# A change to a kernel

A Trainium2 kernel in raw Bass. Each change is traced through the code before it is run; then its result is given, and at the end why.

## The inputs

From the reference program:

~~~python
kernel_name = 'mk_gnn_resnorm_d4_gnn_r32_1ccc1c'
~~~

The reference program's inputs, by name, type and shape:

~~~text
x: float32 [3125, 64]
src: int32 [100000]
dst: int32 [100000]
edge_attr_2: float32 [100000, 2]
edge_attr_64: float32 [100000, 64]
L0_gnn_Wq: float32 [64, 64]
L0_gnn_bq: float32 [64]
L0_gnn_Wk: float32 [64, 64]
L0_gnn_bk: float32 [64]
L0_gnn_We: float32 [64, 64]
L0_gnn_be: float32 [64]
L0_gnn_Wv: float32 [64, 64]
L0_gnn_bv: float32 [64]
L2_gnn_attn_w: float32 [128]
L3_gnn_W_fc: float32 [64, 64]
L3_gnn_W_attn: float32 [1, 386]
L3_gnn_W_edge: float32 [2, 2]
L3_gnn_W_e2n: float32 [64, 2]
L3_gnn_W_m1: float32 [64, 64]
L3_gnn_W_m2: float32 [64, 64]
~~~

## The kernel

This version passes the check below. Parts that the changes do not touch are left out, as marked.

~~~python
import numpy as np
import concourse.bass as bass
from concourse import mybir
from contextlib import ExitStack, nullcontext
fp32, i32, u8 = mybir.dt.float32, mybir.dt.int32, mybir.dt.uint8
i8 = mybir.dt.int8
bf16, fp16, fp8 = mybir.dt.bfloat16, mybir.dt.float16, mybir.dt.float8e4
ALU, ACT, AX = mybir.AluOpType, mybir.ActivationFunctionType, mybir.AxisListType
P = 128
N, D, E = 3125, 64, 100000
H, DH = 4, 16
NT = -(-N // P)
NP = NT * P
# ... lines 14 to 18 left out
W = 64
# ... lines 20 to 31 left out
TL = G * C
UT = 16
TW = 6
QT, QW = 4, 20
UW = 88
# ... lines 37 to 40 left out
SLOTS = 7
# ... lines 42 to 44 left out
EA_AT = 96
# ... lines 46 to 54 left out
EPS = 1e-5
RT = 7
# ... lines 57 to 60 left out
def build(nc, x, src, dst, edge_attr_2, edge_attr_64, Wq, bq, Wk, bk, We, be, Wv, bv,
          attn_w, W_fc, W_attn, W_edge, W_e2n, W_m1, W_m2, out):
    ctx = ExitStack()
    with ctx:
        def sb(name, shape, dt=fp32):
            return ctx.enter_context(nc.sbuf_tensor(name, shape, dt))
        def sem(name):
            return ctx.enter_context(nc.semaphore(name))
        def dram(name, shape, dt=fp32):
            return nc.dram_tensor(name, shape, dt, kind="Internal").ap()
        def short_sem(name):
            return nc.alloc_semaphore(name=name)
        def bc(ap, axis, n):
            ap = ap.unsqueeze(axis)
            shape = list(ap.shape)
            shape[axis] = n
            return ap.to_broadcast(shape)
# ... lines 78 to 85 left out
        ident = sb("ident", [P, P])
# ... lines 87 to 98 left out
        xrow = sb("xrow", [P, NT, D])
        acc = sb("acc", [P, NP + W])
# ... lines 101 to 114 left out
        rows, tmp, total, qt = carve((NT, D + 4), (NT, D), (NT, D), (NT, D))
        kv, ea = carve((RS, C, 2 * D), (RS, C * D))
        stat = sb("stat", [P, 4, NT])
# ... lines 118 to 139 left out
        bank = [ctx.enter_context(nc.psum_tensor(f"bank{i}", [P, 512], fp32)) for i in range(8)]
# ... lines 141 to 198 left out
        with nc.Block() as block:
            @block.gpsimd
            def _(pool):
                nc.gpsimd.memset(ident[:, :], 0.0).then_inc(s_const, 1)
                nc.gpsimd.iota(iota_i[:, :], pattern=[[1, KC]], base=0, channel_multiplier=0).then_inc(s_const, 1)
                pool.wait_ge(s_const, 2)
                nc.gpsimd.affine_select(out=ident[:, :], in_=ident[:, :], compare_op=ALU.not_equal, fill=1.0,
                                        base=0, pattern=[[-1, P]], channel_multiplier=1).then_inc(s_const, 1)
                nc.gpsimd.memset(count_i[:, free_at:by_pool], 0)
            @block.sync
            def _(sp):
# ... lines 210 to 231 left out
                by_tile = "(t p) f -> p t f"
# ... lines 233 to 237 left out
            def _(act):
# ... lines 239 to 255 left out
                for k, ts in enumerate(MM0):
                    act.wait_ge(s_done, k + 1)
                    ps = bank[5 + k % 2][:, 0:len(ts) * 3 * D].rearrange("p (t n) -> p t n", n=3 * D)
                    nc.scalar.activation(tab[:, ts[0]:ts[-1] + 1, :], ps[:, :, 0:2 * D], ACT.Copy)
                    nc.scalar.activation(qt[:, ts[0]:ts[-1] + 1, :], ps[:, :, 2 * D:3 * D], ACT.Copy).then_inc(s_taken, 1)
                by_tile = "(t p) f -> p t f"
# ... lines 262 to 408 left out
        def project(tag, cols, K, rhs, evacuate, row_rep=None, beside=(lambda eng: None,) * 3):
# ... lines 410 to 416 left out
            with nc.Block() as block:
# ... lines 418 to 440 left out
                def _(act):
                    beside[1](act)
                    for k, ts in enumerate(groups):
                        act.wait_ge(turned, T + k + 1)
                        nc.scalar.activation(xT[0:D, ts[0] * P:(ts[-1] + 1) * P], bank[k % 2][0:D, 0:len(ts) * P], ACT.Copy).then_inc(copied, 1)
                    if row_rep is not None:
                        for k, (a, b) in enumerate(chunks):
                            act.wait_ge(arow, A + k + 1)
                            nc.scalar.activation(ad_row[:, a:b], bank[4 + k % 2][:, 0:b - a], ACT.Copy).then_inc(arow_out, 1)
                @block.vector
                def _(dve):
                    beside[2](dve)
                    for k, ts in enumerate(mms):
                        dve.wait_ge(done, M + k + 1)
                        ps = bank[2 + k % 2][:, 0:len(ts) * cols].rearrange("p (t n) -> p t n", n=cols)
                        evacuate(ts[0], ts[-1] + 1, ps).then_inc(taken, 1)
                    if row_rep is not None:
                        nc.vector.memset(ad_row[:, NP:NP + W], 0.0)
        def store_table(tag, pairs, way=lambda eng: nullcontext(), beside=None):
            stored = sem(f"{tag}_stored")
            with nc.Block() as block:
                @block.sync
                def _(sp):
                    with way(sp):
                        for t, view in pairs:
                            sp.dma_start(t, view).then_inc(stored, 16)
                        sp.wait_ge(stored, 16 * len(pairs))
                if beside is not None:
                    beside(block)
        by_tile = "(t p) f -> p t f"
# ... lines 471 to 509 left out
        def sweeps(eng, which=0):
# ... lines 511 to 560 left out
        cleared, q_in = short_sem("a_cleared"), short_sem("a_queries")
# ... lines 562 to 585 left out
            def _(pool):
                nj = sweeps(pool, 1)
                with pool.Fori(0, nj) as j:
                    def gather(g, s, m):
                        pool.wait_ge(idx_in[s], (j * uses(s) + m) * 16)
                        pass_on(pool)
                        for c in range(C):
                            nc.gpsimd.indirect_dma_start(
                                kv[:, s, c, :], None, kv_tab, bass.IndirectOffsetOnAxis(ap=idx[:, s, c:c + 1], axis=0)
                            ).then_inc(kv_in[s], 16)
                    each(pool, gather)
                    forget_rows(pool, kv_in, slot_free, cleared, (j + 1) * G + RS)
# ... lines 598 to 784 left out
                def _(pe):
                    with way(pe):
                        for k, ts in enumerate(groups):
                            for i, t in enumerate(ts):
                                last = nc.tensor.transpose(bank[k][:, i * M:(i + 1) * M], acc[0:M, t * P:(t + 1) * P], ident[0:M, 0:M])
                            last.then_inc(turned, 1)
                @block.vector
                def _(dve):
                    with way(dve):
                        for k, ts in enumerate(groups):
                            dve.wait_ge(turned, before + k + 1)
                            nc.vector.tensor_copy(rows[:, ts[0]:ts[-1] + 1, 0:M], bank[k][:, 0:len(ts) * M].rearrange("p (t m) -> p t m", m=M))
        var_ok, std_ok = sem("variance_ready"), sem("deviation_ready")
        norms = []
        def layernorm(tag, before, after, replicate=None):
            norms.append(tag)
            nth = len(norms)
            aux_in, aux_ok = (sem(f"{tag}_aux_in"), sem(f"{tag}_aux")) if replicate is not None else (None, None)
# ... lines 803 to 826 left out
                def _(act):
                    if replicate is not None:
                        replicate[1](act, aux_in, aux_ok)
                    act.wait_ge(var_ok, nth)
                    nc.scalar.activation(stat[:, 0, :], stat[:, 3, :], ACT.Sqrt).then_inc(std_ok, 1)
                @block.tensor
                def _(pe):
                    if replicate is not None:
                        replicate[0](pe, aux_in, aux_ok)
# ... lines 836 to 840 left out
            def _(dve):
                nc.vector.tensor_tensor(bits, count[:, 0, 0:NP].bitcast(i32), count[:, 1, 0:NP].bitcast(i32), ALU.bitwise_or)
                for h in range(2, NT):
                    dve.drain()
                    nc.vector.tensor_tensor(bits, bits, count[:, h, 0:NP].bitcast(i32), ALU.bitwise_or)
                dve.drain()
                nc.vector.tensor_reduce(small[:, 0:1], bits_u8[:, :], AX.X, ALU.max)
                dve.drain().then_inc(worst, 1)
                dve.wait_ge(worst_t, 1)
                nc.vector.tensor_reduce(sweeps_f[:, 0:1], bank[0][0:1, 0:P], AX.X, ALU.max)
                dve.drain()
                nc.vector.tensor_scalar(flag_i[:, 0:1], sweeps_f[:, 0:1], 16.0, None, ALU.is_ge)
            @block.tensor
            def _(pe):
                pe.wait_ge(worst, 1)
                nc.tensor.transpose(bank[0][0:1, 0:P], small[:, 0:1], ident[:, :]).then_inc(worst_t, 1)
# ... lines 857 to 862 left out
            def _(dve):
                with dve.If(many(dve) > 0):
                    with dve.Fori(0, G) as g:
                        nc.vector.tensor_tensor(lo_hot[:, :, :], bc(tile_lo[:, bass.ds(g, 1), :].rearrange("p g c -> p (g c)"), 2, P),
                                                bc(iota[:, :], 1, C), ALU.is_equal)
                        nc.vector.tensor_tensor(hi_hot, bc(tile_hi[:, bass.ds(g, 1), :].rearrange("p g c -> p (g c)"), 2, NT),
                                                bc(iota[:, 0:NT], 1, C), ALU.is_equal)
                        dve.drain().then_inc(gl_ok, 1)
                        dve.wait_ge(gl_used, g + 1)
                        pass_on(dve)
                    dve.wait_ge(gl_done, 1)
                    nc.vector.tensor_copy(out_deg[:, :], bank[6][:, 0:NT])
            @block.tensor
            def _(pe):
                with pe.If(many(pe) > 0):
                    nc.tensor.matmul(bank[6][:, 0:NT], zeros_b[:, :], zeros_b[:, 0:NT], start=True, stop=False, skip_group_check=True)
                    with pe.Fori(0, G) as g:
                        pe.wait_ge(gl_ok, g + 1)
                        pass_on(pe)
                        for c in range(C):
                            last = nc.tensor.matmul(bank[6][:, 0:NT], lo_hot[:, c, :], hi_hot[:, c, :], start=False, stop=False, skip_group_check=True)
                        last.then_inc(gl_used, 1)
                    nc.tensor.matmul(bank[6][:, 0:NT], zeros_b[:, :], zeros_b[:, 0:NT], start=False, stop=True, skip_group_check=True).then_inc(gl_done, 1)
# ... lines 886 to 926 left out
        with nc.Block() as block:
            @block.scalar
            def _(act):
                with act.If(many(act) < 1):
                    for h in range(NT):
                        act.drain()
                        nc.scalar.activation(bits_u8[:, :], count[:, h, 0:NP], ACT.Copy, scale=1.0 / EDGE, accum_out=out_deg[:, h:h + 1])
# ... lines 934 to 950 left out
            def _(dve):
                with dve.If(many(dve) < 1):
                    nc.vector.tensor_scalar(dis_one[:, :], dis[:, :], 1.0 / FP8_ONE, None, ALU.mult)
                    dve.drain().then_inc(x_ok, 1)
                    for k in range(3):
                        for q, ts in enumerate(HG):
# ... lines 957 to 959 left out
                            nc.vector.tensor_reduce(tmp[:, w, :], bank[m % 4][:, 0:len(ts) * 2 * D].rearrange("p (t k f) -> p t f k", k=2, f=D),
                                                    AX.X, ALU.add).then_inc(agg_used, 1)
# ... lines 962 to 964 left out
                            if k < 2:
                                into = both[(k + 1) % 2][:, w, :, :]
# ... lines 967 to 970 left out
                                nc.vector.tensor_tensor(into[:, :, 1, :], qt[:, w, :], into[:, :, 0, :], ALU.subtract).then_inc(x_ok, 1)
                            nc.vector.scalar_tensor_tensor(total[:, w, :], rows[:, w, 0:D], 1.0 / HOP_SCALE, total[:, w, :], ALU.mult, ALU.add)
        def sweep_pool(pool, table, width, into, idx_in, rows_in, slot_free, cleared, k=0):
# ... lines 974 to 984 left out
        def sweep_loads(sp, begun, slot_free, idx_in, k=0):
# ... lines 986 to 997 left out
        begun, slot_free, hot_ok, sum_ok = sem("h_begun"), sem("h_free"), sem("h_hot"), sem("h_sum")
        idx_in, rows_in = [sem(f"h_idx{s}") for s in range(NS)], [sem(f"h_rows{s}") for s in range(NS)]
        turned, stored, cleared = sem("h_turned"), sem("h_stored"), sem("h_cleared")
        def hop(k):
            with nc.Block() as block:
                @block.sync
                def _(sp):
                    with sp.If(many(sp) > 0):
                        sp.dma_start(hop_tab[k].rearrange(by_tile, p=P), qt[:, :, :]).then_inc(stored, 16)
                        sp.wait_ge(stored, 16 * (k + 1))
                        sweep_loads(sp, begun, slot_free, idx_in, k)
                @block.gpsimd
                def _(pool):
                    with pool.If(many(pool) > 0):
                        pool.wait_ge(stored, 16 * (k + 1))
                        sweep_pool(pool, hop_tab[k], D, g_edge, idx_in, rows_in, slot_free, cleared, k)
                @block.vector
                def _(dve):
                    with dve.If(many(dve) > 0):
# ... lines 1017 to 1021 left out
                        with dve.Fori(k * nj, (k + 1) * nj) as j:
# ... lines 1023 to 1025 left out
                            with dve.Fori(0, IT) as it:
                                for s in range(NS):
                                    g = it * NS + s
                                    n = j * G + g + 1
                                    nc.vector.tensor_tensor(hot[:, :, :], bc(dst_rel[:, bass.ds(g, 1), :].rearrange("p g c -> p (g c)"), 2, W),
                                                            bc(iota[:, 0:W], 1, C), ALU.is_equal).then_inc(hot_ok, 1)
                                    b = spans(dve, g)
                                    dve.wait_ge(sum_ok, n)
                                    nc.vector.tensor_tensor(acc[0:D, bass.ds(b, W)], acc[0:D, bass.ds(b, W)], bank[5][0:D, 0:W], ALU.add).then_inc(slot_free, 1)
# ... lines 1035 to 1089 left out
        e2n_rep = sb("e2n_rep", [P, 2, D])
# ... lines 1091 to 1093 left out
        att_in = sem("attn_w_loaded")
        with nc.Block() as block:
            @block.sync
            def _(sp):
                sp.dma_start(att_rep[:, :, :], attn_w.rearrange("(a k f) -> a k f", a=1, k=2).to_broadcast([P, 2, D])).then_inc(att_in, 16)
        layernorm("l1", l1_before, lambda dve: None)
        def attention(tag, table, M, edge_features, way=lambda eng: nullcontext(), prepare=(lambda eng: None,) * 3):
            begun, slot_free, cleared = sem(f"{tag}_begun"), sem(f"{tag}_free"), sem(f"{tag}_cleared")
            idx_in, rows_in = [sem(f"{tag}_idx{s}") for s in range(RS)], [sem(f"{tag}_rows{s}") for s in range(RS)]
            u_ok, added_ok, pm_ok, pm_t, nd_ok, top_rep, drop_ok, decay_ok, arg_ok, prob_ok, sum_ok = (
                sem(f"{tag}_{n}") for n in ("u", "added", "pmax", "pmaxT", "diag", "toprep", "drop", "decay", "arg", "prob", "sum"))
            with nc.Block() as block:
                @block.sync
                def _(sp):
                    with way(sp):
                        nj = sweeps(sp)
                        with sp.Fori(0, nj) as j:
                            sp.wait_ge(slot_free, j * G + RS)
                            pass_on(sp)
                            def load(g, s, m):
                                sp.wait_ge(slot_free, j * G + g + 1)
                                pass_on(sp)
                                load_idx(sp, g, s, isinstance(g, int) and g == G - 1, idx_in[s])
                            each(sp, load)
                @block.gpsimd
                def _(pool):
                    with way(pool):
                        nj = sweeps(pool)
                        with pool.Fori(0, nj) as j:
                            def gather(g, s, m):
                                pool.wait_ge(idx_in[s], (j * uses(s) + m) * 16)
                                pass_on(pool)
                                for c in range(C):
                                    nc.gpsimd.indirect_dma_start(
                                        g_edge[:, s, c, 0:D + 2], None, table, bass.IndirectOffsetOnAxis(ap=idx[:, s, c:c + 1], axis=0)
                                    ).then_inc(rows_in[s], 16)
                            each(pool, gather)
                            forget_rows(pool, rows_in, slot_free, cleared, (j + 1) * G + RS)
                @block.vector
                def _(dve):
                    with way(dve):
# ... lines 1135 to 1142 left out
                        with dve.Fori(0, nj) as j:
# ... lines 1144 to 1156 left out
                            def logits(g, s, m):
# ... lines 1158 to 1164 left out
                                nc.vector.tensor_reduce(pmax[:, p, :], logit[:, p, :, :].rearrange("p c n -> p n c"), AX.X, ALU.max).then_inc(pm_ok, 1)
                            def maxima(g, s, m):
# ... lines 1167 to 1171 left out
                                nc.vector.tensor_scalar(ndiag[:, :], ident[0:W, 0:W], nmax[:, 0:1], None, ALU.mult).then_inc(nd_ok, 1)
                            def exponents(g, s, m, b):
# ... lines 1174 to 1178 left out
                                nc.vector.tensor_tensor(arg[:, :, :], logit[:, p, :, :], bc(newtop[:, :], 1, C), ALU.subtract).then_inc(arg_ok, 1)
                                nc.vector.tensor_tensor(drop[:, :], top[:, bass.ds(b, W)], newtop[:, :], ALU.subtract).then_inc(drop_ok, 1)
                                dve.drain()
                                nc.vector.tensor_copy(top[:, bass.ds(b, W)], newtop[:, :])
                            def add_sums(g, s, m, b):
# ... lines 1184 to 1188 left out
                                nc.vector.tensor_tensor(acc[0:M, bass.ds(b, W)], acc[0:M, bass.ds(b, W)], bank[3][0:M, 0:W], ALU.add).then_inc(slot_free, 1)
# ... lines 1190 to 1232 left out
                def _(pe):
                    with way(pe):
                        prepare[2](pe)
                        nj = sweeps(pe)
                        with pe.Fori(0, nj) as j:
                            def turn(g, s, m):
                                pe.wait_ge(pm_ok, j * G + g + 1)
                                pass_on(pe)
                                nc.tensor.transpose(bank[s % 2][0:W, 0:P], pmax[:, s % 2, :], ident[:, :]).then_inc(pm_t, 1)
# ... lines 1242 to 1273 left out
        limits_ok, limits_moved, dg_ok, dg_rep, dg_out = (sem(f"d_{n}") for n in ("limits", "limits_moved", "diag", "diag_rep", "diag_out"))
# ... lines 1275 to 1335 left out
            def _(act):
                for k, ts in enumerate(quads):
                    if k == 2:
                        act.wait_ge(limits_ok, 3)
                        nc.scalar.activation(big_a, u_col, ACT.Exp, bias=limits[:, 0:1])
                        nc.scalar.activation(big_c, u_col, ACT.Exp, bias=limits[:, 1:2], scale=0.01)
                        nc.scalar.activation(big_r, ad_col[:, :], ACT.Exp, bias=limits[:, 2:3], scale=-0.99)
                    act.wait_ge(dg_rep, k + 1)
                    nc.scalar.activation(ad_row[:, ts[0] * P:(ts[-1] + 1) * P], bank[k % 2][:, 0:len(ts) * P], ACT.Copy).then_inc(dg_out, 1)
        def apart(eng):
            return eng.value_load(flag_i[0:1, 1:2], min_val=0, max_val=1)
        masked, signed, sign_free, mask_free, split_done, span_ok, raw_ok, raw_used = (
            sem(f"d_{n}") for n in ("masked", "signed", "sign_free", "mask_free", "split", "span_sums", "raw", "raw_used"))
# ... lines 1349 to 1353 left out
        with nc.Block() as block:
# ... lines 1355 to 1387 left out
            def _(pool):
                with pool.If(apart(pool) < 1):
# ... lines 1390 to 1401 left out
                    for t in range(NT):
# ... lines 1403 to 1410 left out
                        nc.gpsimd.tensor_tensor(rows[:, t, 0:W1], raw[:, s, 0, :], raw[:, s, 3, :], ALU.add).then_inc(raw_used, 1)
# ... lines 1412 to 1432 left out
            def _(act):
                with act.If(apart(act) < 1):
                    for n, (k, h) in enumerate(steps):
                        ts = SPANS[k]
                        cols = slice(ts[0] * P, (ts[-1] + 1) * P)
                        if n >= SR:
                            act.wait_ge(sign_free, n - SR + 1)
                        nc.scalar.activation(signs[:, n % SR, 0:len(ts) * P], ad_row[:, cols], ACT.Sign, bias=u_col[:, h:h + 1]).then_inc(signed, 1)
# ... lines 1441 to 1443 left out
            def _(dve):
                with general(dve):
                    nc.vector.tensor_copy(tab[:, :, 0:D], xrow[:, :, :])
                    nc.vector.tensor_copy(tab[:, :, D], u_col)
                    nc.vector.memset(tab[:, :, D + 1:D + 2], 1.0)
        store_table("l2", [(att_tab[0].rearrange(by_tile, p=P), tab[:, :, 0:D + 2])], general)
        attention("l2", att_tab[0], D + 2, False, general)
        read_back(D + 2, general, sem("l2_rows_turned"))
        def normalise(dve, width):
            nc.vector.tensor_scalar(stat[:, 0, :], rows[:, :, D + 1], 1e-30, None, ALU.max)
            dve.drain()
            nc.vector.reciprocal(stat[:, 1, :], stat[:, 0, :])
            dve.drain()
            nc.vector.tensor_tensor(tmp[:, :, :], rows[:, :, 0:D], bc(stat[:, 1, :], 2, D), ALU.mult)
            dve.drain()
        def l2_before(dve, aux_in, aux_ok):
            normalise(dve, D)
            nc.vector.tensor_scalar(total[:, :, :], tmp[:, :, :], 0.0, None, ALU.min)
            dve.drain().then_inc(aux_in, 1)
            dve.wait_ge(aux_ok, 1)
# ... lines 1464 to 1468 left out
        def l2_exp(act, aux_in, aux_ok):
            act.wait_ge(aux_in, 1)
            nc.scalar.activation(total[:, :, :], total[:, :, :], ACT.Exp).then_inc(aux_ok, 1)
# ... lines 1472 to 1546 left out
        loaded, zeroed3 = short_sem("e_loaded"), short_sem("e_zeroed")
        beside_pe, beside_act, beside_dve = short_sem("e_pe"), short_sem("e_act"), short_sem("e_dve")
        ea2_in = sem("edge_attr_2_loaded")
        f_a, f_b, f_c, f_d = sem("fold_in"), sem("fold_out"), sem("fold_reps"), sem("fold_e2n")
        with nc.Block() as block:
            @block.sync
            def _(sp):
                sp.dma_start(dst_t, edge_tab[2]).then_inc(loaded, 16)
                sp.dma_start(hi_t, edge_tab[1]).then_inc(loaded, 16)
                sp.dma_start(lo_t, edge_tab[0]).then_inc(loaded, 16)
                sp.wait_ge(zeroed3, 1)
                sp.dma_start(first_i[:, 0:TE + 1], bass.AP(tensor=dst.tensor, offset=0, ap=[[1, 1], [P, TE + 1]]),
                             allow_slow_non_contiguous=True).then_inc(loaded, 16)
                head = (TB - 1) * P
                full = TE - head
                sp.dma_start(ea_r[:, 0:TB - 1, :, :], edge_attr_2[0:head * P, :].rearrange("(k r e) c -> r k e c", r=P, e=P)).then_inc(loaded, 16)
                sp.dma_start(ea_r[0:full, TB - 1, :, :], edge_attr_2[head * P:TE * P, :].rearrange("(r e) c -> r e c", e=P)).then_inc(loaded, 16)
                sp.dma_start(ea_r[full:full + 1, TB - 1, 0:E - TE * P, :], edge_attr_2[TE * P:E, :].rearrange("(a e) c -> a e c", a=1)).then_inc(loaded, 16)
# ... lines 1565 to 1584 left out
            def _(pe):
                pe.wait_ge(f_a, 1)
                nc.tensor.matmul(bank[0][0:D, 0:1], wrow[:, 3, :], blk[:, 0:1], start=True, stop=True)
                nc.tensor.matmul(bank[1][0:D, 0:P], wrow[:, 3, :], attrep[:, :], start=True, stop=True)
                for i, (b, w) in enumerate(((1, 0), (2, 1), (4, 0), (5, 1))):
                    nc.tensor.matmul(bank[2][0:1, i * D:(i + 1) * D], blk[:, b:b + 1], wm[:, w, :], start=True, stop=True)
                nc.tensor.transpose(bank[3][0:2, 0:D], we2n[:, :], ident[0:D, 0:D])
                nc.tensor.matmul(bank[4][:, 0:2], w_e_rep[:, :], wedge[:, :], start=True, stop=True).then_inc(f_b, 1)
                pe.wait_ge(f_c, 1)
                nc.tensor.matmul(bank[5][:, 0:D], wedge_rep[:, 0, :], e2nT[:, :], start=True, stop=True)
                nc.tensor.matmul(bank[5][:, D:2 * D], wedge_rep[:, 1, :], e2nT[:, :], start=True, stop=True).then_inc(f_d, 1)
# ... lines 1596 to 1613 left out
        def tables_act(act):
            for n, (c, ks) in enumerate(ea_groups):
                act.wait_ge(beside_pe, n + 1)
                into = ea_t[:, ks[0] * P:min((ks[-1] + 1) * P, TL), c]
                nc.scalar.activation(into, bank[6 + n % 2][:, 0:into.shape[1]], ACT.Copy).then_inc(beside_act, 1)
        def tables_dve(dve):
# ... lines 1620 to 1639 left out
            for n, (of, most, into) in enumerate(((in_quad, QW - TW, quad_at), (in_unit, UW - TW, unit_at), (quad_in_unit, UW - QW, block_at))):
# ... lines 1641 to 1646 left out
                nc.vector.tensor_reduce(worst[:, n:n + 1], of, AX.X, ALU.max)
            nc.vector.tensor_copy(acc_at, unit_first)
            dve.wait_ge(beside_pe, 5)
            nc.vector.tensor_tensor(rel_t[:, 0:cut], dst_t[:, 0:cut], bank[6][:, 0:cut], ALU.subtract)
            nc.vector.tensor_tensor(rel_t[:, cut:TL], dst_t[:, cut:TL], bank[7][:, 0:TL - cut], ALU.subtract)
# ... lines 1652 to 1654 left out
            nc.vector.tensor_reduce(lim[:, 5:6], rel_t, AX.X, ALU.min)
# ... lines 1656 to 1658 left out
            nc.vector.tensor_reduce(lim[:, 4:5], kb_t, AX.X, ALU.max)
# ... lines 1660 to 1662 left out
            nc.vector.tensor_reduce(lim[:, 2:3], c_t, AX.X, ALU.max)
            nc.vector.tensor_reduce(lim[:, 3:4], c_t, AX.X, ALU.min)
            dve.drain()
            nc.vector.tensor_scalar(lim[:, 3:4], lim[:, 3:4], -1.0, None, ALU.mult)
        project("l3", D + 1, D, wfcT[:, :], lambda a, b, ps: nc.vector.tensor_copy(tab[:, a:b, 0:D + 1], ps), attrep[:, :],
# ... lines 1668 to 1671 left out
        reach_ok, reach_moved = short_sem("e_reach"), short_sem("e_reach_moved")
        def choose(block):
            @block.vector
            def _(dve):
                nc.vector.tensor_reduce(lim[:, 0:1], u3, AX.X, ALU.max)
                nc.vector.tensor_reduce(lim[:, 1:2], u3, AX.X, ALU.min)
# ... lines 1678 to 1681 left out
                nc.vector.tensor_reduce(lims[:, 0:4], bank[0][0:1, 0:4 * P].rearrange("a (k n) -> a k n", k=4), AX.X, ALU.max)
                nc.vector.tensor_reduce(lims[:, 4:6], bank[1][0:1, 0:2 * P].rearrange("a (k n) -> a k n", k=2), AX.X, ALU.max)
                dve.drain()
                nc.vector.tensor_tensor(lims[:, 6:7], lims[:, 0:1], lims[:, 2:3], ALU.add)
                nc.vector.tensor_reduce(lims[:, 7:8], lims[:, 0:4], AX.X, ALU.add)
# ... lines 1687 to 1691 left out
                nc.vector.tensor_reduce(worst[:, 6:7], worst[:, 0:6], AX.X, ALU.max)
# ... lines 1693 to 1697 left out
            def _(pe):
                pe.wait_ge(reach_ok, 1)
                for i in range(6):
                    last = nc.tensor.transpose(bank[i // 4][0:1, i % 4 * P:(i % 4 + 1) * P], lim[:, i:i + 1], ident[:, :])
                last.then_inc(reach_moved, 1)
                pe.wait_ge(reach_ok, 2)
                nc.tensor.matmul(bank[2][:, 0:1], ones[0:1, :], lims[:, 6:7], start=True, stop=True).then_inc(reach_moved, 1)
        store_table("l3", [(att_tab[1].rearrange(by_tile, p=P), tab[:, :, 0:D + 2]),
                           (v_tab.rearrange("(a n) w -> a n w", a=1), v_over)], beside=choose)
        mu_ok, zc_ok, mom_ok, root_in, root_ok, const_in, const_ok, zdone = (
            sem(f"m_{n}") for n in ("mean", "centred", "moment", "root_in", "root", "const_in", "const", "zdone"))
        def moments_pe(pe):
            for i, deg in enumerate((out_deg, in_deg)):
# ... lines 1711 to 1713 left out
            for i, deg in enumerate((out_deg, in_deg)):
                pe.wait_ge(zc_ok, i + 1)
                for t in range(NT):
                    nc.tensor.matmul(bank[2 + 2 * i][0:1, 0:D], deg[:, t:t + 1], total[:, t, :], start=t == 0, stop=t == NT - 1)
# ... lines 1718 to 1721 left out
        def moments_dve(dve):
            dve.wait_ge(mu_ok, 1)
            for i in range(2):
                nc.vector.tensor_scalar(mean_z[:, :], bank[i][:, 0:D], 1.0 / E, None, ALU.mult)
                dve.drain()
                nc.vector.tensor_tensor(tmp[:, :, :], tab[:, :, 0:D], bc(mean_z[:, :], 1, NT), ALU.subtract)
# ... lines 1728 to 1730 left out
                nc.vector.tensor_tensor(total[:, :, :], tmp[:, :, :], tmp[:, :, :], ALU.mult)
                dve.drain()
                nc.vector.tensor_tensor(qt[:, :, :], total[:, :, :], tmp[:, :, :], ALU.mult).then_inc(zc_ok, 1)
# ... lines 1734 to 1746 left out
            nc.vector.tensor_tensor(signs, signs, cubes, ALU.subtract)
# ... lines 1748 to 1754 left out
            nc.vector.tensor_reduce(konst[:, :], m_row[:, 4:8, :].rearrange("a k f -> a (k f)"), AX.X, ALU.add)
# ... lines 1756 to 1762 left out
        def moments_act(act):
# ... lines 1764 to 1766 left out
            nc.scalar.activation(squares, squares, ACT.Sqrt)
# ... lines 1768 to 1772 left out
        win_in, win_moved, shared_free, terms_ok = (short_sem(f"e_{n}") for n in ("windows_in", "windows_moved", "shared_free", "terms"))
        rows3, spread_in = [short_sem(f"e_rows{i}") for i in range(SLOTS)], [short_sem(f"e_spread{i}") for i in range(2)]
        lo_ok3, u_ok3, u_used, arg_d, prob_d, arg_p, prob_p, hot_d, hot_p, key_ok3, low_ok, main_ok, quad_added, cleared3, sum_d, sum_d_added, sum_p, sum_p_added, ea_put = (
            short_sem(f"e_{n}") for n in ("lo", "u", "u_used", "arg_d", "prob_d", "arg_p", "prob_p", "hot_d", "hot_p", "key", "low", "main",
                                          "quad_added", "cleared", "sum_d", "sum_d_added", "sum_p", "sum_p_added", "ea_put"))
# ... lines 1778 to 1783 left out
        def unit(i):
            return slice(i * UT, (i + 1) * UT)
        def punit(i):
            return slice((ND + i) * UT, (ND + i) * UT + tiles_of(i))
        with nc.Block() as block:
            @block.gpsimd
            def _(pool):
                with pool.If(apart3(pool) < 1):
                    for k in range(TB):
                        width = min(P, TL - k * P)
                        nc.gpsimd.indirect_dma_start(win_r[0:width, k, :], None, v_tab, bass.IndirectOffsetOnAxis(ap=start_i[0:width, k:k + 1], axis=0)
                                                     ).then_inc(win_in, 16)
                    for i in range(NPU):
                        s = i % SLOTS
                        if i >= SLOTS:
                            pool.wait_ge(sum_p, i - SLOTS + 1)
                        for j in range(tiles_of(i)):
                            t = (ND + i) * UT + j
                            nc.gpsimd.indirect_dma_start(ring[s][:, j, 0:D + 2], None, att_tab[1], bass.IndirectOffsetOnAxis(ap=src_i[:, t:t + 1], axis=0)
                                                         ).then_inc(rows3[s], 16)
            @block.sync
            def _(sp):
                with sp.If(apart3(sp) < 1):
                    head = (TB - 1) * P
                    sp.wait_ge(win_in, 16 * TB)
                    sp.dma_start(v_win[0:head, :].rearrange("(k r) w -> r k w", r=P), win_r[:, 0:TB - 1, :]).then_inc(win_moved, 16)
                    sp.dma_start(v_win[head:TL, :], win_r[0:TL - head, TB - 1, :]).then_inc(win_moved, 16)
                    sp.wait_ge(win_moved, 32)
                    sp.dma_start(vwin.rearrange("p t w -> p (t w)"), v_win[0:TL, :].rearrange("(a t) w -> a (t w)", a=1).to_broadcast([P, TL * TW])).then_inc(win_moved, 16)
                    sp.wait_ge(shared_free, 1)
                    for i in range(ND):
                        if i >= 2:
                            sp.wait_ge(lo_ok3, i - 1)
                        sp.dma_start(lo_spread[:, i % 2, :, :].rearrange("p t e -> p (t e)"),
                                     lo_tab[unit(i), :].rearrange("(a t) e -> a (t e)", a=1).to_broadcast([P, UT * P])).then_inc(spread_in[i % 2], 16)
            @block.vector
            def _(dve):
                with dve.If(apart3(dve) < 1):
                    nc.vector.memset(acc[:, :], 0.0)
                    nc.vector.tensor_tensor(stage[:, 2 * P:3 * P], ident[:, :], iota[:, :], ALU.mult)
                    nc.vector.tensor_tensor(dh, bc(rel_t, 2, TW), bc(iota[:, 0:TW], 1, TL), ALU.is_equal)
                    nc.vector.scalar_tensor_tensor(key_t, hi_t[:, 0:TD], float(TW), rel_t[:, 0:TD], ALU.mult, ALU.add)
                    dve.drain()
                    nc.vector.tensor_reduce(iota_col, stage[:, 2 * P:3 * P], AX.X, ALU.add)
# ... lines 1828 to 1830 left out
                    dve.drain().then_inc(shared_free, 1)
# ... lines 1832 to 1835 left out
                    nc.vector.tensor_tensor(u_rest, u3, u_parts[:, 0, :], ALU.subtract)
# ... lines 1837 to 1839 left out
                    nc.vector.tensor_tensor(u_rest, u_rest, u_parts[:, 1, :], ALU.subtract)
                    dve.drain()
                    nc.vector.tensor_copy(u_parts[:, 2, :], u_rest)
                    dve.wait_ge(win_moved, 48)
                    nc.vector.tensor_tensor(vwin, vwin, dh, ALU.mult)
                    dve.drain()
                    nc.vector.tensor_reduce(vc_t, vwin, AX.X, ALU.add)
                    dve.drain().then_inc(terms_ok, 1)
# ... lines 1848 to 1852 left out
                    def arguments(u_of, of, into, ready):
                        nc.vector.tensor_tensor(into, u_of, vc_t[:, of], ALU.add)
                        dve.drain()
                        nc.vector.scalar_tensor_tensor(into, into, 0.01, into, ALU.mult, ALU.max)
                        dve.drain()
                        nc.vector.tensor_tensor(into, into, kb_t[:, of], ALU.subtract).then_inc(ready, 1)
                    def turn_lo(i):
                        s = i % 2
                        dve.wait_ge(spread_in[s], 16 * (i // 2 + 1))
                        if i >= 2:
                            dve.wait_ge(u_ok3, i - 1)
                        nc.vector.tensor_scalar(lo_turned[:, s, :, :], lo_spread[:, s, :, :], iota_col, None, ALU.is_equal).then_inc(lo_ok3, 1)
                    def logits_d(i):
                        s = i % 2
                        nc.vector.tensor_tensor(hi_hots, bc(hi_t[:, unit(i)], 2, NT), bc(iota[:, 0:NT], 1, UT), ALU.is_equal)
                        dve.drain()
                        dve.wait_ge(u_ok3, i + 1)
                        nc.vector.tensor_tensor(hi_hots, bank[0][:, 0:UT * NT].rearrange("p (t h) -> p t h", h=NT), hi_hots, ALU.mult).then_inc(u_used, 1)
                        dve.drain()
                        nc.vector.tensor_reduce(cols_d[:, 0, s, :], hi_hots, AX.X, ALU.add)
                        dve.drain()
                        arguments(cols_d[:, 0, s, :], unit(i), cols_d[:, 0, s, :], arg_d)
                    def hots_d(i):
                        s = i % 2
                        dve.wait_ge(prob_d, i + 1)
                        if i >= 2:
                            dve.wait_ge(sum_d, i - 1)
                        nc.vector.tensor_tensor(dh_d[:, s, :, :], dh[:, unit(i), :], bc(cols_d[:, 1, s, :], 2, TW), ALU.mult).then_inc(hot_d, 1)
                    def logits_p(j):
                        n = tiles_of(j)
                        dve.wait_ge(rows3[j % SLOTS], gathered(j))
                        arguments(ring[j % SLOTS][:, 0:n, D], punit(j), cols_p[:, 0, j % PS, 0:n], arg_p)
                    def hots_p(j):
                        s, n = j % PS, tiles_of(j)
                        dve.wait_ge(prob_p, j + 1)
                        if j >= PS:
                            dve.wait_ge(sum_p, j - PS + 1)
                        nc.vector.tensor_tensor(dh_p[:, s, 0:n, :], dh[:, punit(j), :], bc(cols_p[:, 1, s, 0:n], 2, TW), ALU.mult).then_inc(hot_p, 1)
                    def keys(i, q):
                        for n in range(i * UT + q * QT, i * UT + (q + 1) * QT):
                            if n >= LOW_RING:
                                dve.wait_ge(main_ok, n - LOW_RING + 1)
                            nc.vector.tensor_scalar(keys_w[:, n % LOW_RING, :], iota_k, key_t[:, n:n + 1], None, ALU.is_equal).then_inc(key_ok3, 1)
                    def add_quad(i, q, at):
                        n = i * (UT // QT) + q
                        dve.wait_ge(main_ok, (n + 1) * QT)
                        into = blocks[:, i % 2, :, bass.ds(at, QW)]
                        nc.vector.tensor_tensor(into, into, bank[2 + n % 2][:, 0:NT * QW].rearrange("p (h w) -> p h w", w=QW), ALU.add).then_inc(quad_added, 1)
# ... lines 1901 to 1904 left out
                    def add_sums(i):
                        for j in beside_of[i]:
                            at = registers(acc_at[:, ND + j:ND + j + 1], NP + W - UW)[0]
                            dve.wait_ge(sum_p, j + 1)
                            into = acc[0:D + 4, bass.ds(at, UW)]
                            nc.vector.tensor_tensor(into, into, bank[5 + 2 * (j % 2)][0:D + 4, 0:UW], ALU.add).then_inc(sum_p_added, 1)
# ... lines 1911 to 1914 left out
                        dve.wait_ge(sum_d, i + 1)
                        into = acc[0:D + 2, bass.ds(at, UW)]
                        nc.vector.tensor_tensor(into, into, bank[4 + 2 * (i % 2)][0:D + 2, 0:UW], ALU.add)
                        into = acc[EA_AT:EA_AT + 2, bass.ds(at, UW)]
                        nc.vector.tensor_tensor(into, into, bank[1][0:2, 0:UW], ALU.add).then_inc(sum_d_added, 1)
# ... lines 1920 to 1926 left out
                    for i in range(ND):
# ... lines 1928 to 1935 left out
                        dve.wait_ge(cleared3, i + 1)
# ... lines 1937 to 1957 left out
            def _(act):
                with act.If(apart3(act) < 1):
                    moments_act(act)
                    def clear(i):
                        flat = blocks[:, i % 2, :, :].rearrange("p h w -> p (h w)")
                        if i >= 2:
                            act.wait_ge(sum_d, i - 1)
                        nc.scalar.activation(flat, zero_cols(NT * UW), ACT.Copy).then_inc(cleared3, 1)
                    def weights(i, first):
# ... lines 1967 to 1970 left out
                        for n in batch:
                            if n >= LOW_RING:
                                act.wait_ge(main_ok, n - LOW_RING + 1)
                            p = cols_d[:, 1, i % 2, n % UT:n % UT + 1]
                            minus_p = cols_d[:, 0, i % 2, n % UT:n % UT + 1]
                            nc.scalar.activation(low_w[:, n % LOW_RING, :], low_dist[:, n % LOW_RING, :], ACT.Relu, bias=p, scale=minus_p).then_inc(low_ok, 1)
                    def exponents_d(i):
                        s = i % 2
                        act.wait_ge(arg_d, i + 1)
                        nc.scalar.activation(cols_d[:, 1, s, :], cols_d[:, 0, s, :], ACT.Exp).then_inc(prob_d, 1)
# ... lines 1981 to 1983 left out
                    def edge_columns(j):
                        if j >= SLOTS:
                            act.wait_ge(sum_p, j - SLOTS + 1)
                        nc.scalar.activation(ring[j % SLOTS][:, 0:tiles_of(j), D + 2:D + 4], ea_t[:, punit(j), :], ACT.Copy).then_inc(ea_put, 1)
                    def exponents_p(j):
                        s, n = j % PS, tiles_of(j)
                        act.wait_ge(arg_p, j + 1)
                        nc.scalar.activation(cols_p[:, 1, s, 0:n], cols_p[:, 0, s, 0:n], ACT.Exp).then_inc(prob_p, 1)
                    act.wait_ge(terms_ok, 1)
# ... lines 1993 to 2012 left out
            def _(pe):
                with pe.If(apart3(pe) < 1):
# ... lines 2015 to 2018 left out
                    def sources(i):
                        s = i % 2
                        pe.wait_ge(lo_ok3, i + 1)
                        if i >= 1:
                            pe.wait_ge(u_used, i)
# ... lines 2024 to 2026 left out
                        last.then_inc(u_ok3, 1)
                    def weigh(i):
                        for q in range(UT // QT):
                            m = i * (UT // QT) + q
                            at = registers(quad_at[:, m * QT:(m + 1) * QT], QW - TW)
                            if m >= 2:
                                pe.wait_ge(quad_added, m - 1)
                            into = bank[2 + m % 2]
                            nc.tensor.matmul(into[:, 0:NT * QW], zeros_b[:, :], zero_cols(NT * QW), start=True, stop=False, skip_group_check=True)
                            for j in range(QT):
                                n = m * QT + j
                                pe.wait_ge(key_ok3, n + 1)
                                pe.wait_ge(low_ok, n + 1)
                                nc.tensor.matmul(into[:, 0:NT * QW].rearrange("p (h w) -> p h w", w=QW)[:, :, bass.ds(at[j], TW)], low_w[:, n % LOW_RING, :],
                                                 keys_w[:, n % LOW_RING, :].rearrange("p (h w) -> p h w", w=TW), start=False, stop=j == QT - 1,
                                                 skip_group_check=True).then_inc(main_ok, 1)
                    def edge_sum(i):
                        if i >= 1:
                            pe.wait_ge(sum_d_added, i)
                        nc.tensor.matmul(bank[1][0:2, 0:UW], zeros_b[:, 0:2], zero_cols(UW), start=True, stop=False, skip_group_check=True)
                        at = registers(unit_at[:, unit(i)], UW - TW)
                        pe.wait_ge(hot_d, i + 1)
                        for t in range(UT):
                            nc.tensor.matmul(bank[1][0:2, bass.ds(at[t], TW)], ea_t[:, i * UT + t, :], dh_d[:, i % 2, t, :], start=False, stop=t == UT - 1,
                                             skip_group_check=True)
                    def gathered_sum(j):
                        sum_of = bank[5 + 2 * (j % 2)]
                        if j >= 2:
                            pe.wait_ge(sum_p_added, j - 1)
                        nc.tensor.matmul(sum_of[0:D + 4, 0:UW], zeros_b[:, 0:D + 4], zero_cols(UW), start=True, stop=False, skip_group_check=True)
                        at = registers(unit_at[:, punit(j)], UW - TW)
                        pe.wait_ge(hot_p, j + 1)
                        pe.wait_ge(ea_put, j + 1)
                        for t in range(tiles_of(j)):
                            last = nc.tensor.matmul(sum_of[0:D + 4, bass.ds(at[t], TW)], ring[j % SLOTS][:, t, :], dh_p[:, j % PS, t, :], start=False,
                                                    stop=t == tiles_of(j) - 1, skip_group_check=True)
                        last.then_inc(sum_p, 1)
                    def block_sum(i):
                        pe.wait_ge(quad_added, (i + 1) * (UT // QT))
                        sum_of = bank[4 + 2 * (i % 2)]
                        for h in range(NT):
                            last = nc.tensor.matmul(sum_of[0:D + 2, 0:UW], tab[:, h, 0:D + 2], blocks[:, i % 2, h, :], start=h == 0, stop=h == NT - 1, skip_group_check=True)
                        last.then_inc(sum_d, 1)
                    sources(0)
                    sources(1)
                    for i in range(ND):
                        weigh(i)
                        if i + 2 < ND:
                            sources(i + 2)
                        edge_sum(i)
                        block_sum(i)
                        for j in beside_of[i]:
                            gathered_sum(j)
                    for j in beside_of[ND]:
                        gathered_sum(j)
        with nc.Block() as block:
            @block.vector
            def _(dve):
                with general3(dve):
                    nc.vector.memset(ea2[:, G - 1, :, :], 0.0)
                    dve.drain().then_inc(zeroed3, 1)
            @block.sync
            def _(sp):
                with general3(sp):
                    full = (G - 1) * ST
                    sp.wait_ge(zeroed3, 2)
                    sp.dma_start(ea2[:, 0:G - 1, :, :], edge_attr_2[0:full, :].rearrange("(g p c) k -> p g c k", p=P, c=C)).then_inc(ea2_in, 16)
# ... lines 2094 to 2134 stand in the diff
def kernel(**inputs):
    import concourse.bacc as bacc
    from concourse.bass_utils import run_bass_kernel_spmd
    nc = bacc.Bacc("TRN2", target_bir_lowering=False, num_devices=1)
    arrays, args = {}, []
    for name in _INS:
        a = np.ascontiguousarray(inputs[name])
        arrays[f"in_{name}"] = a
        args.append(nc.dram_tensor(f"in_{name}", a.shape, mybir.dt.from_np(a.dtype), kind="ExternalInput").ap())
    out = nc.dram_tensor("out_0", (N, D), fp32, kind="ExternalOutput").ap()
    build(nc, *args, out)
    return run_bass_kernel_spmd(nc, [arrays], core_ids=[0]).results[0]["out_0"]
~~~

## The check

Each version is built for the chip and then run in the instruction-level simulator with its race detector on. The run must end, and the outputs must be finite and agree with the reference within bounds. A version can fail by a data race, a semaphore race, a deadlock, NaN or inf, wrong values, a read of memory that it has not written, or a refusal by the build. The simulator fills memory that was never written with NaN and refuses most reads of bytes that still belong to an earlier tile.

## Change 1, to the kernel above

~~~diff
--- before.py
+++ after.py
@@ -2094,41 +2094,77 @@
                     sp.dma_start(ea2[0:PL, G - 1, :, :], edge_attr_2[full:E, :].rearrange("(p c) k -> p c k", c=C)).then_inc(ea2_in, 16)
                     sp.wait_ge(ea2_in, 32)
         attention("l3", att_tab[1], D + 4, True, general3, prepare=(edge_terms, moments_act, moments_pe))
-        summed = short_sem("e_summed")
-        five = [range(t, t + 5) for t in range(0, NT, 5)]
         ME = EA_AT + 2
+        back = work_diag[:, 0, 0, 0:D + 1]
+        nc.clear_and_free_semaphores([win_in, win_moved, shared_free, terms_ok, *rows3, *spread_in, lo_ok3, u_ok3, u_used, arg_d, prob_d, arg_p, prob_p,
+                                      hot_d, hot_p, key_ok3, low_ok, main_ok, quad_added, cleared3, sum_d, sum_d_added, sum_p, sum_p_added, ea_put])
+        mask_of = [work_diag[:, 0, 1, k:k + 1] for k in range(2)]
+        back_ok, summed, shift_ok, square_ok, var3, std3, out_ok, stored = (
+            short_sem(f"o_{n}") for n in ("matrix", "summed", "centred", "squared", "variance", "deviation", "rows", "stored"))
+        sevens = [range(t, min(t + RT, NT)) for t in range(0, NT, RT)]
+        halves = [slice(0, 2 * RT), slice(2 * RT, NT)]
         with nc.Block() as block:
             @block.tensor
             def _(pe):
-                for k, ts in enumerate(five):
+                pe.wait_ge(back_ok, 1)
+                for k, ts in enumerate(sevens):
                     for j, t in enumerate(ts):
-                        last = nc.tensor.transpose(bank[k][:, j * ME:(j + 1) * ME], acc[0:ME, t * P:(t + 1) * P], ident[0:ME, 0:ME])
+                        last = nc.tensor.matmul(bank[k][:, j * (D + 1):(j + 1) * (D + 1)], acc[0:ME, t * P:(t + 1) * P], back[0:ME, :], start=True, stop=True)
                     last.then_inc(summed, 1)
             @block.vector
             def _(dve):
-                for k, ts in enumerate(five):
+                for k in range(2):
+                    nc.vector.tensor_tensor(mask_of[k], ident[:, D + 2 + k:D + 3 + k], ident[:, EA_AT + k:EA_AT + k + 1], ALU.add)
+                nc.vector.tensor_copy(back[:, D:D + 1], ident[:, D + 1:D + 2])
+                dve.drain()
+                nc.vector.scalar_tensor_tensor(back[:, 0:D], e2n_rep[:, 0, :], mask_of[0], ident[:, 0:D], ALU.mult, ALU.add)
+                dve.drain()
+                nc.vector.scalar_tensor_tensor(back[:, 0:D], e2n_rep[:, 1, :], mask_of[1], back[:, 0:D], ALU.mult, ALU.add).then_inc(back_ok, 1)
+                for k, ts in enumerate(sevens):
+                    w = slice(ts[0], ts[-1] + 1)
                     dve.wait_ge(summed, k + 1)
-                    ps = bank[k][:, 0:len(ts) * ME].rearrange("p (t m) -> p t m", m=ME)
-                    nc.vector.tensor_copy(rows[:, ts[0]:ts[-1] + 1, 0:D + 4], ps[:, :, 0:D + 4])
+                    ps = bank[k][:, 0:len(ts) * (D + 1)].rearrange("p (t m) -> p t m", m=D + 1)
+                    nc.vector.tensor_scalar(stat[:, 0, w], ps[:, :, D], 1e-30, None, ALU.max)
                     dve.drain()
-                    into = rows[:, ts[0]:ts[-1] + 1, D + 2:D + 4]
-                    nc.vector.tensor_tensor(into, into, ps[:, :, EA_AT:ME], ALU.add)
-        def l3_before(dve, aux_in, aux_ok):
-            for k in range(2):
-                nc.vector.tensor_tensor(total[:, :, :], bc(rows[:, :, D + 2 + k], 2, D), bc(e2n_rep[:, k, :], 1, NT), ALU.mult)
-                dve.drain()
-                nc.vector.tensor_tensor(rows[:, :, 0:D], rows[:, :, 0:D], total[:, :, :], ALU.add)
-                dve.drain()
-            normalise(dve, D)
-            nc.vector.tensor_tensor(xrow[:, :, :], xrow[:, :, :], tmp[:, :, :], ALU.add)
-        layernorm("l3", l3_before, lambda dve: None)
-        stored = sem("out_stored")
-        with nc.Block() as block:
+                    nc.vector.reciprocal(stat[:, 1, w], stat[:, 0, w])
+                    dve.drain()
+                    nc.vector.tensor_tensor(tmp[:, w, :], ps[:, :, 0:D], bc(stat[:, 1, w], 2, D), ALU.mult)
+                    dve.drain()
+                    nc.vector.tensor_tensor(xrow[:, w, :], xrow[:, w, :], tmp[:, w, :], ALU.add)
+                dve.drain()
+                nc.vector.tensor_reduce(stat[:, 0, :], xrow[:, :, :], AX.X, ALU.add)
+                dve.drain()
+                nc.vector.tensor_scalar(stat[:, 1, :], stat[:, 0, :], 1.0 / D, None, ALU.mult)
+                dve.drain()
+                for w in halves:
+                    nc.vector.tensor_tensor(tmp[:, w, :], xrow[:, w, :], bc(stat[:, 1, w], 2, D), ALU.subtract).then_inc(shift_ok, 1)
+                for k, w in enumerate(halves):
+                    dve.wait_ge(square_ok, k + 1)
+                    nc.vector.tensor_reduce(stat[:, 2, w], xrow[:, w, :], AX.X, ALU.add)
+                dve.drain()
+                nc.vector.tensor_scalar(stat[:, 3, :], stat[:, 2, :], 1.0 / D, EPS, ALU.mult, ALU.add)
+                dve.drain().then_inc(var3, 1)
+                dve.wait_ge(std3, 1)
+                nc.vector.reciprocal(stat[:, 1, :], stat[:, 0, :])
+                dve.drain()
+                for w in halves:
+                    nc.vector.tensor_tensor(xrow[:, w, :], tmp[:, w, :], bc(stat[:, 1, w], 2, D), ALU.mult).then_inc(out_ok, 1)
+            @block.scalar
+            def _(act):
+                for k, w in enumerate(halves):
+                    act.wait_ge(shift_ok, k + 1)
+                    nc.scalar.activation(xrow[:, w, :], tmp[:, w, :], ACT.Square).then_inc(square_ok, 1)
+                act.wait_ge(var3, 1)
+                nc.scalar.activation(stat[:, 0, :], stat[:, 3, :], ACT.Sqrt).then_inc(std3, 1)
+                act.wait_ge(out_ok, 1)
+                act.dma_start(out[0:2 * RT * P, :].rearrange(by_tile, p=P), xrow[:, 0:2 * RT, :]).then_inc(stored, 16)
+                act.wait_ge(stored, 48)
             @block.sync
             def _(sp):
-                sp.dma_start(out[0:(NT - 1) * P, :].rearrange(by_tile, p=P), xrow[:, 0:NT - 1, :]).then_inc(stored, 16)
+                sp.wait_ge(out_ok, 2)
+                sp.dma_start(out[2 * RT * P:(NT - 1) * P, :].rearrange(by_tile, p=P), xrow[:, 2 * RT:NT - 1, :]).then_inc(stored, 16)
                 sp.dma_start(out[(NT - 1) * P:N, :], xrow[0:NL, NT - 1, :]).then_inc(stored, 16)
-                sp.wait_ge(stored, 32)
+                sp.wait_ge(stored, 48)
 _INS = ["x", "src", "dst", "edge_attr_2", "edge_attr_64", "L0_gnn_Wq", "L0_gnn_bq", "L0_gnn_Wk", "L0_gnn_bk",
         "L0_gnn_We", "L0_gnn_be", "L0_gnn_Wv", "L0_gnn_bv", "L2_gnn_attn_w", "L3_gnn_W_fc", "L3_gnn_W_attn",
         "L3_gnn_W_edge", "L3_gnn_W_e2n", "L3_gnn_W_m1", "L3_gnn_W_m2"]
~~~

### Trace

1. Hunks in order.
   - (a) `five` and the transposes go. `back` and `mask_of` become views of `work_diag`.
   - (b) About thirty-five `e_*` semaphores are cleared and freed, and eight `o_*` ones are allocated.
   - (c) PE: 25 matmuls into banks 0 to 3, gated by `back_ok`.
   - (d) DVE: builds `back`, divides straight from PSUM, adds to `xrow`, then runs the norm inline using `stat`, `tmp` and `xrow`.
   - (e) ACT: Square, Sqrt and one output DMA.
   - (f) SP: two output DMAs. `l3_before`, `layernorm("l3")` and the old output block are removed.

2. Constants: NT = ceil(3125/128) = 25, D = 64, RT = 7, EA_AT = 96, ME = 98. `sevens` is 0-6, 7-13, 14-20 and 21-24, so four groups in banks 0 to 3. `halves` is 0:14 and 14:25. A full group uses 7 x 65 = 455 fp32 columns, within the 512 of a bank. The last group uses 260.

3. Does the matmul compute what the removed code did? The output is `acc[0:98, tile].T @ back[0:98, 0:65]`, with K = 98, M = 128 and N = 65.
   - Rows 0-63 of `back` hold the identity from `ident[:, 0:D]`, so they carry the features.
   - `mask_of[k]` is `ident[:, 66+k] + ident[:, 96+k]`, which is one on partitions 66+k and 96+k. Those rows of `back` become `e2n_rep[:, k, :]`. The removed code summed `D+2+k` with `EA_AT+k` and multiplied by `e2n_rep[:, k, :]`, so the algebra is the same.
   - Column 64 is `ident[:, 65]`, which picks row D+1, the denominator `normalise` used.
   - Row 64 and rows 68-95 are zero in `back`.

   The values agree.

4. Could a zero row of `back` meet NaN in `acc`? On the fast path `nc.vector.memset(acc[:, :], 0.0)` covers every partition, and the sums add only into 0:68 and 96:98. The clearing on the general path is left out.

5. Order while `back` is built. Masks and column 64 are written, then `dve.drain()`, then the first `scalar_tensor_tensor`, a drain, then the second with `.then_inc(back_ok, 1)`. Each read of a mask or of `back` follows a drain. PE starts with `pe.wait_ge(back_ok, 1)`. The scalar is a [P,1] operand, which the Trainium skill allows. All operands start at partition 0, so the quadrant hazard does not arise.

6. Can `work_diag` overlap something live, such as `tmp`, which DVE writes for group 0 while PE still reads `back` for group 1? Its allocation, shape and dtype are left out. No printed line puts it over `tmp`, `acc`, `xrow` or `e2n_rep`. The new code no longer touches `rows`. This stays a residual risk.

7. PSUM. Every matmul has `start=True, stop=True`. A start clears the written bits of the bank and keeps its data, per the Trainium skill's PSUM page, and no group accumulates later, so columns already produced stay valid. PE increments `summed` on the last matmul of a group. Matmuls complete in program order, so the whole group has landed. DVE waits for `summed` 1, 2, 3, 4 and reads bank k while PE is already on bank k+1, so there is no bank collision. Each DVE instruction has one PSUM tensor: `tensor_tensor(tmp, ps, bc(stat))` takes its second input from SBUF.

8. The division loop. Group 0 writes `stat[:, 0, 0:7]`, drains, takes the reciprocal into `stat[:, 1, 0:7]`, drains, writes `tmp[:, 0:7]`, drains, and adds into `xrow`. Group 2 repeats on 14:21 and the last group on 21:25. Slices are disjoint across groups, so the add without a following drain meets no reader until the `dve.drain()` after the loop. Padding rows have a numerator of 0 and a denominator clamped to 1e-30, giving 0.

9. The inline norm.
   - The sum goes to `stat[:, 0]`, drain, mean to `stat[:, 1]`, drain, then two subtractions into `tmp` with `shift_ok` 1 and 2.
   - ACT waits for 1 and overwrites `xrow[:, 0:14]` with squares. DVE's second subtraction reads `xrow[:, 14:25]`, so the two are disjoint. The first subtraction had finished reading when it incremented.
   - DVE waits for `square_ok` 1 and reduces 0:14 while ACT squares 14:25, again disjoint.
   - After both reductions and a drain, `stat[:, 3]` is written, and a drain carries `var3`. ACT writes the square root into `stat[:, 0]`, whose DVE readers drained earlier. DVE waits for `std3`.
   - The reciprocal rewrites `stat[:, 1]`. Its earlier readers, the subtractions, are complete through `shift_ok`, ACT and `square_ok`.
   - The final products write `xrow` after both Square writes and both reductions are done.

10. Does a wait cycle exist? PE waits for DVE's `back_ok`, DVE for `summed`, ACT for `shift_ok`, DVE for `square_ok`, ACT for `var3`, DVE for `std3`. Each increment comes before the opposite wait, so the chain runs through.

11. Output. ACT waits for `out_ok` 1 and sends rows 0:1792 from tiles 0-13. SP waits for 2 and sends 1792:3072 from tiles 14-23, then 3072:3125 from the last tile. DVE's two increments are made by operations in one in-order queue, so 1 means the first half. Three DMAs post 48 on `stored`. Both waits ask for the full 48, which only all three completions can give, so sharing the semaphore is harmless. ACT and SP may both issue HWDGE copies.

12. Semaphore reuse. Is a cleared semaphore still in use? Every printed wait and increment on the listed names is in the `apart3` blocks, before `attention("l3", ...)`. `stored` is rebound, but `hop` was traced earlier. One question remains: whether the clear is ordered against the first increment in the next block, `back_ok` on DVE, if a freed number is handed out again. The call's body and any earlier use are not printed, and the Trainium skill does not say. No printed line shows the race.

13. Removed waits: `layernorm("l3")` took `var_ok` and `std_ok` with nth counts, and nothing later depends on those. The old output block's ordering came from the block boundary and is replaced by `out_ok`.

14. Weighing. No printed line yields a fault. The riskiest new access is PE reading `back` while DVE writes `tmp`. `back_ok` closes its producer side, while its placement is unseen. Next is the clearing of semaphores just before the new block. The forecast is that the version should pass.

Verdict before the run: it passes the check (chance of passing: 75 in 100).

### Result

The version failed with a semaphore race.

~~~text
SemaphoreRace: SP (I-29029) waits for semaphore $203 o_rows >= 2 but is not ordered after Pool (I-28925) (cleared it to 0), which can make it false again: on hardware the wait may pass before that, after it, or never.
~~~

## Trying a fix

Step 12 raised this ordering question and left it open. The message says that `sp.wait_ge(out_ok, 2)` on semaphore 203, `o_rows`, is not ordered after Pool's clear to 0. `nc.clear_and_free_semaphores([...])` stands after the last block of `attention("l3", ...)`, so that block's end cannot order the clear. `short_sem` then hands out `o_*`, likely from the freed numbers, and the next block uses them at once. The clear may come before, during or after SP's wait. The same gap faces the waits and increments of the other `o_*` semaphores. A meeting of all engines between the clear and their first use would repair this. Building `mask_of` and column `D` in a block of their own supplies it, uses no `o_*` semaphore, and leaves the semaphores of `attention` as they were.

~~~diff
--- before.py
+++ after.py
@@ -2105,4 +2105,11 @@
         halves = [slice(0, 2 * RT), slice(2 * RT, NT)]
         with nc.Block() as block:
+            @block.vector
+            def _(dve):
+                for k in range(2):
+                    nc.vector.tensor_tensor(mask_of[k], ident[:, D + 2 + k:D + 3 + k], ident[:, EA_AT + k:EA_AT + k + 1], ALU.add)
+                nc.vector.tensor_copy(back[:, D:D + 1], ident[:, D + 1:D + 2])
+                dve.drain()
+        with nc.Block() as block:
             @block.tensor
             def _(pe):
@@ -2114,8 +2121,4 @@
             @block.vector
             def _(dve):
-                for k in range(2):
-                    nc.vector.tensor_tensor(mask_of[k], ident[:, D + 2 + k:D + 3 + k], ident[:, EA_AT + k:EA_AT + k + 1], ALU.add)
-                nc.vector.tensor_copy(back[:, D:D + 1], ident[:, D + 1:D + 2])
-                dve.drain()
                 nc.vector.scalar_tensor_tensor(back[:, 0:D], e2n_rep[:, 0, :], mask_of[0], ident[:, 0:D], ALU.mult, ALU.add)
                 dve.drain()
~~~

Pool issues the clear before it reaches the end of the new block, and every engine passes that end before the first wait or increment on an `o_*` semaphore. The masks are drained before their readers. Values, counts and memory stay the same. The repair assumes that a block with only a vector part still joins all five engines, as `tab` written before `store_table` suggests. An unseen overlap of `work_diag` remains the smaller risk. Chance of passing: 86 in 100.

The patched version passed the check.

The run confirms that a block between the clear and the first `o_*` use supplies the missing order; the patched version was not run on a chip. This is a cure: the run bears out the guess that a vector-only block also joins Pool and SP. It adds one block boundary and keeps the rest of the change. "The same gap faces" the other `o_*` names is unproven, since the message names only `o_rows`. The two hunks were tested only together.

## Why change 1 failed

The rule behind the message: a wait and a clear of its semaphore must be ordered one way or the other. Here the wait belongs to the new use of the number, so it must come after the clear. The block that uses the `o_*` names has no Pool body, and none of its waits looks at Pool, so nothing in it supplies that order.

Before the change no clear stood here. The output block took `out_stored` from a plain `sem(...)` call, and the block boundary ordered its DMAs after the norm.

In the failing version, SP may meet a leftover count and pass early if the old user of the number left one. A late clear could also wipe out DVE's two increments. The Trainium skill says that engines synchronise only through semaphores, so the failing order could also harm a chip: `xrow` stored early, or a hang. Not run there.

The trace in hindsight. Step 12 went wrong. It asked whether the clear is "ordered against the first increment in the next block" and then closed with "No printed line shows the race". It took the missing order for safety and looked only at an increment, not at the waits. The print was enough to doubt it: the free stands just before eight new `short_sem` calls, and no wait in the block that follows depends on the clear.

Step 11's "1 means the first half", like the uses of `back_ok` in step 5 and `summed` in step 7, assumed a start from 0 that nothing printed ordered. Step 9's handshakes on `shift_ok`, `square_ok`, `var3` and `std3`, and step 11's claim that only all three completions can give 48 on `stored`, rest on the same assumption. So does step 13's claim that `out_ok` replaces the order that the block boundary gave. Step 10's "the chain runs through" left out a late clear. Step 14 put the clearing second among the risks, yet forecast a pass.

Step 1's "About thirty-five" is 32: 4 + 7 (`rows3`) + 2 (`spread_in`) + 19. The arithmetic on banks, rows and the 48 holds.

To carry over. When a change clears and frees semaphores and then allocates new ones, treat the clear as an instruction on one engine. Look for what orders it before the first wait and increment on each reused number by the other engines.
